# A change to a kernel

A Trainium2 kernel in raw Bass for eight cores. Each change is traced through the code before it is run; then its result is given, and at the end why.

## The inputs

The reference program's inputs, by name, type and shape, before any split over the cores:

~~~text
L0_attn_hidden_states: float32 [2, 512, 512]
L0_attn_w_qa: float32 [512, 192]
L0_attn_g_qa: float32 [192]
L0_attn_w_qb: float32 [192, 6144]
L0_attn_w_kva: float32 [512, 128]
L0_attn_g_kva: float32 [64]
L0_attn_w_kvb: float32 [64, 8192]
L0_attn_w_o: float32 [4096, 512]
L0_ffn_lora_A: float32 [8, 16, 512]
L0_ffn_lora_B: float32 [8, 512, 16]
L0_ffn_W: float32 [512, 512]
L0_ffn_bias: float32 [512]
L0_ffn_lora_weights: float32 [8]
L0_c: float32 [2, 512]
L0_wmod: float32 [512, 3072]
~~~

## The kernel

This version passes the check below. Parts that the changes do not touch are left out, as marked.

~~~python
from contextlib import ExitStack
import numpy as np
import concourse.bass as bass
from concourse import mybir
CORES = 8
B, S, H = 2, 512, 512
NH = 32
QR, KVR, RD, ND, VD = 192, 64, 64, 128, 128
P = 128
KT = S // P
HC = H // P
QRB = QR - P
LAT = QR + KVR + RD
WQ_COLS = QR + KVR
GH = 4
G = NH // GH
SECTIONS = 6
SCALING = (ND + RD) ** -0.5
EPS_LN, EPS_RMS = 1e-5, 1e-6
SHIFT_A, SCALE_A, GATE_A, SHIFT_B, SCALE_B, GATE_B = range(SECTIONS)
WARM_UP = 16
KEEP_WARM = 3
KEEP_WARM_EARLY = 3
KEEP_WARM_LATE = 5
PIECES = (slice(0, H // 2), slice(H // 2, 3 * H // 4), slice(3 * H // 4, H))
T_LAG = 3
WO_LAG = 7
O_LAG = 10
PROBS = 6
RAW_WQ = 3
WO_RING = 6
W_RING = 4
EARLY_ABSORB = 4
ABSORBED_IN = {3: 4, 5: 5, 11: 6, 15: 7}
GATE_A_AT, GATE_B_AT = 6, 19
GATE_STEPS = (7, 10, 14), (20, 22, 27)
SUM_AT = {GATE_A: 0, SHIFT_B: 1, GATE_B: 2, SCALE_B: 0}
SUMMED_IN = {GATE_A: (1, 2, 3, 4), SHIFT_B: (10, 11, 11, 12), GATE_B: (15, 15, 18, 18), SCALE_B: (23, 26, 30, 31)}
def build(nc, x, c_col, w_lat, g_lat_q, g_lat_k, wq_pack, rope_pack, wv_pack, wo_pack, w_mod, w_mod_a,
# ... lines 40 to 42 left out
    ALU = mybir.AluOpType
    ACT = mybir.ActivationFunctionType
    AX_X = mybir.AxisListType.X
    ctx = ExitStack()
    with ctx:
        def sb(name, shape, dt=fp32, where=ctx):
            return where.enter_context(nc.sbuf_tensor(name, shape, dt))
        def sem(name):
            return ctx.enter_context(nc.semaphore(name))
# ... lines 52 to 55 left out
        gq = sb("gq", [P, 2])
        gk = sb("gk", [P, KVR])
        bias_b = sb("bias_b", [P, H])
        c_in = sb("c_in", [P, HC])
# ... lines 60 to 79 left out
        qb_lo = sb("qb_lo", [P, P], f32r)
        wq_in = sb("wq_in", [P, RAW_WQ, GH, WQ_COLS])
        rope_in = sb("rope_in", [P, RAW_WQ, 2, GH, RD])
        wh = sb("wh", [P, W_RING, 2, GH, P], f32r)
        wl = sb("wl", [P, W_RING, GH, P], f32r)
        first = ExitStack()
# ... lines 86 to 88 left out
        w_l = sb("w_l", [P, HC, LAT], where=first)
        kp = sb("kp", [P, KT, P], where=first)
        k_raw = sb("k_raw", [P, KT, RD], where=first)
        k_rot = sb("k_rot", [P, KT, RD], where=first)
        sq_k = sb("sq_k", [P, KT, KVR], where=first)
        first.close()
        pt_hi = sb("pt_hi", [P, 2, KT, GH, P], f32r)
        pt_lo = sb("pt_lo", [P, 2, KT, GH, P], f32r)
        q_tok = sb("q_tok", [P, 2 * P])
        ssq = sb("ssq", [P, 1 + KT])
        nrm = sb("nrm", [P, 1 + KT])
        rms = sb("rms", [P, 1 + KT])
        qs = sb("qs", [P, GH, P])
        q_sin = sb("q_sin", [P, GH, RD])
# ... lines 103 to 127 left out
        late.close()
        probs = sb("probs", [P, PROBS, S])
        ps = [ctx.enter_context(nc.psum_tensor(f"ps{i}", [P, S], fp32)) for i in range(8)]
        s_bank, t_bank, pv_bank, q_bank, v_bank, o_bank = ps[0:2], ps[2:4], ps[4], ps[5], ps[6], ps[7]
        turn_bank, q_lat_bank, silu_bank = ps[0:4], ps[4], ps[5]
        kv_bank, kt_bank = ps[6:8], ps[0:2]
        ld_c, ld_ident, ld_lat, ld_rope, ld_gain, ld_bias, ld_lora, ld_ffn, stored = (
            sem(n) for n in ("ld_c", "ld_ident", "ld_lat", "ld_rope", "ld_gain", "ld_bias", "ld_lora", "ld_ffn", "stored"))
        ld_x = [sem(f"ld_x{t}") for t in range(KT)]
        ld_mod = [[sem(f"ld_mod{s}_{k}") for k in range(HC)] for s in range(SECTIONS)]
        ld_wq, ld_rw, ld_wvo = ([sem(f"{n}{g}") for g in range(G)] for n in ("ld_wq", "ld_rw", "ld_wvo"))
        dve_step, pool_step = sem("dve_step"), sem("pool_step")
        ones_ready, e_ready, silu_ready, shift_ready, var_ready, sd_ready, xn_act, xn_dve, turned, diag_ready, mod_ready = (
            sem(n) for n in ("ones_ready", "e_ready", "silu_ready", "shift_ready", "var_ready", "sd_ready", "xn_act", "xn_dve",
                             "turned", "diag_ready", "mod_ready"))
        silu_rows, h_ready = (sem(n) for n in ("silu_rows", "h_ready"))
        q_lat_done, kv_done, q_squared, k_squared, q_nrm, k_nrm, q_tok_ready, kp_ready, kc_ready = (
            sem(n) for n in ("q_lat_done", "kv_done", "q_squared", "k_squared", "q_nrm", "k_nrm",
                             "q_tok_ready", "kp_ready", "kc_ready"))
        k_rope_copied, k_roped = (sem(n) for n in ("k_rope_copied", "k_roped"))
        q_lat_turned, k_turned, qlat_hi, qlat_lo, kt_hi_ready, kt_lo_ready = (
            sem(n) for n in ("q_lat_turned", "k_turned", "qlat_hi", "qlat_lo", "kt_hi_ready", "kt_lo_ready"))
        absorbed, w_hi_ready, w_lo_ready, rope_hi_ready, rope_lo_ready = (
            sem(n) for n in ("absorbed", "w_hi_ready", "w_lo_ready", "rope_hi_ready", "rope_lo_ready"))
        q_done, q_copied, q_roped, qt_done, q_hi_ready, q_lo_ready = (
            sem(n) for n in ("q_done", "q_copied", "q_roped", "qt_done", "q_hi_ready", "q_lo_ready"))
        s_done, max_ready, exp_done, rec_ready, normed, normed_dve, t_done, t_hi_ready, t_lo_ready = (
            sem(n) for n in ("s_done", "max_ready", "exp_done", "rec_ready", "normed", "normed_dve", "t_done", "t_hi_ready",
                             "t_lo_ready"))
        pv_done, x_ready, v_done, v_hi_ready, v_lo_ready, wo_hi_ready, wo_lo_ready, o_done = (
            sem(n) for n in ("pv_done", "x_ready", "v_done", "v_hi_ready", "v_lo_ready", "wo_hi_ready", "wo_lo_ready",
                             "o_done"))
        chunk_summed = sem("chunk_summed")
        mod2_ready = sem("mod2_ready")
        o_half, w_ffn_gated = sem("o_half"), sem("w_ffn_gated")
        wo_lo_dve, gate_size = sem("wo_lo_dve"), sem("gate_size")
        pv_half, mod_summed, mod_used, extra_copied, gate_abs, gate_ready, lora_b_ready = (
            sem(n) for n in ("pv_half", "mod_summed", "mod_used", "extra_copied", "gate_abs", "gate_ready",
                             "lora_b_ready"))
        x2_ready, var2_ready, sd2_ready, xn2_ready, turned2, h2_act, h2_dve, lora_done, lora_ready, xb_ready = (
            sem(n) for n in ("x2_ready", "var2_ready", "sd2_ready", "xn2_ready", "turned2", "h2_act", "h2_dve",
                             "lora_done", "lora_ready", "xb_ready"))
        ffn_done, y_ready = sem("ffn_done"), sem("y_ready")
        block = ctx.enter_context(nc.Block())
        def slots():
            return range(NH)
        def tokens(t):
            return x_own[:, :] if t == 0 else x_rest[:, t - 1, :]
        def group_in(g):
            return g if 0 <= g < G else None
        def absorb_bank(g):
            return (t_bank[0], t_bank[1], o_bank, v_bank)[g] if g < EARLY_ABSORB else v_bank
        def key_half(k):
            tiles = slice(2 * k, 2 * k + 2)
            return tiles, slice(2 * k * P, 2 * (k + 1) * P), kv_bank[k][:, 0:2 * P].rearrange("p (t d) -> p t d", d=P)
        def copied_before(i):
            return 2 if GATE_B_AT < i else 0
        def on_vector(i):
            return i >= WO_LAG and i % GH == GH - 1
        def split_on_vector(m):
            return m in (NH - 5, NH - 3, NH - 1)
        def wo_split_by(m):
            before = sum(split_on_vector(n) for n in range(m + 1))
            return (wo_lo_dve, before) if split_on_vector(m) else (wo_lo_ready, m + 1 - before)
        def ffn_bank(k):
            return (t_bank[1], pv_bank, v_bank)[k][:, 0:PIECES[k].stop - PIECES[k].start]
        def queries_by(g):
            return g + 2 if g >= 0 else 0
        def query_part(g, half):
            heads = slice(2 * half, 2 * half + 2) if g == 0 else slice(0, GH)
            return (half + 1 if g == 0 else queries_by(g), heads, slice(heads.start * P, heads.stop * P),
                    q_lat_bank if g == 0 and half else q_bank)
        def values_of(g):
            return v_hi[:, g % 2, :], v_lo[:, g % 2, :]
        def normed_by(i):
            before = sum(on_vector(n) for n in range(i + 1))
            return (normed_dve, before) if on_vector(i) else (normed, i + 1 - before)
        def wait_count(eng, semaphore, count):
            if count > 0:
                eng.wait_ge(semaphore, count)
        @block.sync
        def _(sp):
            def load_wq(g):
                if g >= RAW_WQ:
                    sp.wait_ge(absorbed, g - RAW_WQ + 1)
                    sp.wait_ge(rope_lo_ready, 2 * (g - RAW_WQ + 1))
                sp.dma_start(wq_in[:, g % RAW_WQ], wq_pack[g]).then_inc(ld_wq[g], 16)
                sp.dma_start(rope_in[:, g % RAW_WQ], rope_pack[g]).then_inc(ld_rw[g], 16)
            def load_wo(g):
                if g >= 2:
                    sp.wait_ge(v_done, g - 1)
                    sp.wait_ge(wo_lo_ready, GH * (g - 1))
                sp.dma_start(wv_in[:, g % 2], wv_pack[g]).then_inc(ld_wvo[g], 16)
                sp.dma_start(wo_in[:, g % 2], wo_pack[g]).then_inc(ld_wvo[g], 16)
            def load_mod(section, sections_before):
                wait_count(sp, mod_summed, sections_before)
                for k in range(HC):
                    sp.dma_start(wm[:, k, :], w_mod[section, :, k, :]).then_inc(ld_mod[section][k], 16)
            sp.dma_start(c_in[:, :], c_col).then_inc(ld_c, 16)
            sp.dma_start(x_own[:, :], x[0:P, :]).then_inc(ld_x[0], 16)
            sp.dma_start(ident[:, :], ident_in).then_inc(ld_ident, 16)
            for t in range(1, KT):
                sp.dma_start(x_rest[:, t - 1, :], x[t * P:(t + 1) * P, :]).then_inc(ld_x[t], 16)
            for c in range(HC):
                for place, section in enumerate((SCALE_A, SHIFT_A)):
                    sp.dma_start(wm_a[:, place, c, :], w_mod_a[place, c]).then_inc(ld_mod[section][c], 16)
                if c == 1:
                    sp.dma_start(w_l[:, :, :], w_lat).then_inc(ld_lat, 16)
            sp.dma_start(gq[:, :], g_lat_q).then_inc(ld_gain, 16)
            sp.dma_start(gk[:, :], g_lat_k.partition_broadcast(P)).then_inc(ld_gain, 16)
            sp.dma_start(ropek[:, :, :, :], rope_k).then_inc(ld_rope, 16)
            sp.dma_start(ropeq[:, :, :], rope_q).then_inc(ld_rope, 16)
            load_wq(0)
            load_wq(1)
            load_wq(2)
            load_wq(3)
            load_mod(GATE_A, 0)
            load_wq(4)
            load_wo(0)
            load_wo(1)
            for g in range(5, G):
                load_wq(g)
            for g in range(2, G):
                if g <= 4:
                    load_mod((SHIFT_B, GATE_B, SCALE_B)[g - 2], g - 1)
                load_wo(g)
                if g == 5:
                    sp.dma_start(bias_b[:, :], bias.partition_broadcast(P)).then_inc(ld_bias, 16)
                    sp.dma_start(lora_a_sb[:, :, :], lora_a).then_inc(ld_lora, 16)
                    sp.dma_start(lora_b_sb[:, :], lora_b).then_inc(ld_lora, 16)
                    sp.dma_start(lora_w_sb[:, :], lora_w).then_inc(ld_lora, 16)
                    sp.dma_start(w_ffn_sb[:, :, :], w_ffn).then_inc(ld_ffn, 16)
            for k, cols in enumerate(PIECES):
                sp.wait_ge(y_ready, k + 1)
                sp.dma_start(out[:, cols], y[:, cols]).then_inc(stored, 16)
            sp.wait_ge(stored, 16 * len(PIECES))
        @block.tensor
        def _(pe):
            mm = nc.tensor.matmul
            turn = nc.tensor.transpose
            def mod_columns(bank, col, place):
                for n in range(HC):
                    last = mm(bank[:, col + n:col + n + 1], mod_sum[:, place, n * P:(n + 1) * P], ones[:, 0:1],
                              start=True, stop=True)
                return last
            def mod_rows(bank, place):
                return mm(bank[:, :], ones[:, :], mod_sum[:, place, :], start=True, stop=True)
            def absorb(g):
                pe.wait_ge(ld_wq[g], 16)
                bank = absorb_bank(g)
                for h in range(GH):
                    mm(bank[:, h * P:h * P + KVR], wq_in[:, g % RAW_WQ, h, 0:P], wq_in[:, g % RAW_WQ, h, QR:WQ_COLS],
                       start=True, stop=True)
                for h in range(GH):
                    last = mm(bank[0:QRB, h * P + KVR:(h + 1) * P], wq_in[:, g % RAW_WQ, h, P:QR],
                              wq_in[:, g % RAW_WQ, h, QR:WQ_COLS], start=True, stop=True)
                last.then_inc(absorbed, 1)
            def query(g, half=0):
                _, heads, cols, bank = query_part(g, half)
                pe.wait_ge(w_hi_ready, 2 * (g + 1))
                pe.wait_ge(w_lo_ready, 2 * (g + 1))
                pe.wait_ge(rope_hi_ready, g + 1)
                pe.wait_ge(rope_lo_ready, 2 * (g + 1))
                if g == 0:
                    pe.wait_ge(qlat_hi, 2)
                    pe.wait_ge(qlat_lo, 2)
                else:
                    pe.wait_ge(q_lo_ready, queries_by(g - 1))
                hi_a = wh[:, g % W_RING, 0, heads].rearrange("p h d -> p (h d)")
                lo_a = wl[:, g % W_RING, heads].rearrange("p h d -> p (h d)")
                hi_lo_b = wh[:, g % W_RING, 1, heads].rearrange("p h d -> p (h d)")
                mm(bank[:, cols], qa_lo[:, :], hi_a, start=True, stop=False)
                mm(bank[:, cols], qa_hi[:, :], lo_a, start=False, stop=False)
# ... lines 301 to 303 left out
            def turn_query(g, half=0):
                count, heads, _, bank = query_part(g, half)
                pe.wait_ge(q_roped, count)
                for h in range(heads.start, heads.stop):
                    last = turn(bank[:, h * P:(h + 1) * P], qs[:, h, :], ident[:, :])
                last.then_inc(qt_done, 1)
            def keep_warm(count, bank=o_bank):
                for _ in range(count):
                    mm(bank[:, 0:P], ones[:, :], ones[:, :], start=True, stop=True)
            def turn_keys(k):
                pe.wait_ge(kp_ready, k + 1)
                pe.wait_ge(k_roped, k + 1)
                for t in range(2):
                    last = turn(kt_bank[k][:, t * P:(t + 1) * P], kp[:, 2 * k + t, :], ident[:, :])
                last.then_inc(k_turned, 1)
            pe.wait_ge(ones_ready, 1)
            keep_warm(WARM_UP)
            pe.wait_ge(ld_ident, 16)
            def turn_tokens(t):
                pe.wait_ge(xn_act if t < 2 else xn_dve, t + 1 if t < 2 else t - 1)
                for c in range(HC):
                    last = turn(turn_bank[c][:, t * P:(t + 1) * P], xn[:, t, c * P:(c + 1) * P], ident[:, :])
                last.then_inc(turned, 1)
            pe.wait_ge(diag_ready, HC)
            mm(silu_bank[:, :], ones[:, :], h_t[:, 0, :], start=True, stop=True).then_inc(silu_rows, 1)
            turn_tokens(0)
            for t in range(1, KT):
# ... lines 331 to 340 left out
            for c in range(HC):
                pe.wait_ge(h_ready, c + 1)
                last = mm(q_lat_bank[:, 0:QR], h_t[:, c, 0:P], w_l[:, c, 0:QR], start=(c == 0), stop=(c == HC - 1))
                if c == HC - 1:
# ... lines 345 to 382 left out
            def turn_probs(i):
                pe.wait_ge(*normed_by(i))
                if i == 1:
                    pe.wait_ge(w_lo_ready, 2 * 2)
                wait_count(pe, t_lo_ready, i - 1)
                for j in range(KT):
                    last = turn(t_bank[i % 2][:, j * P:(j + 1) * P], probs[:, i % PROBS, j * P:(j + 1) * P], ident[:, :])
                last.then_inc(t_done, 1)
            def weigh_latents(g, part):
                if part is pt_hi:
                    pe.wait_ge(t_hi_ready, GH * (g + 1))
                    if g == 0:
                        pe.wait_ge(kc_ready, 2)
                    wait_count(pe, x_ready, g)
                else:
                    pe.wait_ge(t_lo_ready, GH * (g + 1))
                for j in range(KT):
                    last = mm(pv_bank[:, :], kc[:, j, :], part[:, g % 2, j].rearrange("p h q -> p (h q)"),
                              start=(part is pt_hi and j == 0), stop=(part is pt_lo and j == KT - 1))
                last.then_inc(pv_half if part is pt_hi else pv_done, 1)
            def values(g):
                pe.wait_ge(ld_wvo[g], 32)
                pe.wait_ge(x_ready, g + 1)
                wait_count(pe, v_lo_ready, g)
                wait_count(pe, w_lo_ready, 2 * min(G, EARLY_ABSORB + g + 2))
                wait_count(pe, extra_copied, copied_before(GH * (g + 2) + 1))
                for h in range(GH):
                    cols = slice(h * P, (h + 1) * P)
                    last = mm(v_bank[:, cols], wv_in[:, g % 2, h, :], x_sb[:, cols], start=True, stop=True)
                last.then_inc(v_done, 1)
# ... lines 413 to 425 left out
            def project_last_group():
# ... lines 427 to 429 left out
                for k in range(2):
                    pe.wait_ge(exp_done, NH)
                    half = slice(k * H // 2, (k + 1) * H // 2)
                    for h in range(GH):
                        m = NH - GH + h
                        pe.wait_ge(*wo_split_by(m))
                        cols, r = slice(h * P, (h + 1) * P), m % WO_RING
                        bank = s_bank[k][:, 0:H // 2]
                        mm(bank, lo[:, cols], wo_hi[:, r, half], start=(h == 0), stop=False)
# ... lines 439 to 516 left out
        def _(dve):
            v = nc.vector
            chain = [0]
            def link(ins):
                chain[0] += 1
                ins.then_inc(dve_step, 1)
                dve.wait_ge(dve_step, chain[0])
            dve.wait_ge(ones_ready, 2)
            dve.wait_ge(e_ready, 1)
            link(v.tensor_scalar(e_col[:, :], e_col[:, :], 1.0, None, ALU.add))
            link(v.reciprocal(e_col[:, :], e_col[:, :]))
            v.tensor_tensor(s_col[:, :], c_in[:, :], e_col[:, :], ALU.mult).then_inc(silu_ready, 1)
            def sum_chunk(place, rows, k):
                total = mod_sum[:, place, :]
                if k == 0:
                    return v.tensor_scalar(total, rows, s_col[:, 0:1], None, ALU.mult)
                return v.scalar_tensor_tensor(total, rows, s_col[:, k:k + 1], total, ALU.mult, ALU.add)
            def norm_tokens(n):
                tiles = (range(1), range(1, KT))[n]
                for t in tiles:
                    dve.wait_ge(ld_x[t], 16)
                    last = v.bn_stats(stats[:, t, :], tokens(t))
                link(last)
                for t in tiles:
                    last = v.bn_aggr(mv[:, t, :], stats[:, t, :])
                last.then_inc(var_ready, 1)
            def norm_scales(n):
                part = (slice(0, 1), slice(1, KT))[n]
                dve.wait_ge(var_ready, n + 1)
                dve.wait_ge(sd_ready, n + 1)
                link(v.reciprocal(rs[:, part], sd[:, part]))
                v.scalar_tensor_tensor(shift[:, part], mv[:, part, 0], -1.0, rs[:, part], ALU.mult,
                                       ALU.mult).then_inc(shift_ready, 1)
# ... lines 550 to 554 left out
                                ALU.mult).then_inc(diag_ready, 1)
            norm_scales(0)
            norm_tokens(1)
            norm_scales(1)
            dve.wait_ge(shift_ready, 2)
            for t in range(2, KT):
                v.tensor_scalar(xn[:, t, :], tokens(t), mv[:, t, 0:1], rs[:, t:t + 1],
                                ALU.subtract, ALU.mult).then_inc(xn_dve, 1)
            dve.wait_ge(silu_rows, 1)
            for c in range(HC):
                for place, section in enumerate((SCALE_A, SHIFT_A)):
                    dve.wait_ge(ld_mod[section][c], 16)
                    v.tensor_tensor_reduce(wm_a[:, place, c, :], wm_a[:, place, c, :], silu_bank[:, :], 1.0, (1.0, 0.0)[place],
                                           ALU.mult, ALU.add, accum_out=mod_col[:, place, c:c + 1]).then_inc(mod_ready, 1)
            def absorbed_low(g):
                dve.wait_ge(w_hi_ready, 2 * (g + 1))
                bank = absorb_bank(g)
                parts = bank[:, :].rearrange("p (h a d) -> p a h d", a=2, d=KVR)
                v.tensor_tensor(wl[:, g % W_RING, :, 0:KVR], parts[:, 0], wh[:, g % W_RING, 0, :, 0:KVR].bitcast(fp32),
                                ALU.subtract).then_inc(w_lo_ready, 1)
                v.tensor_tensor(wh[QRB:P, g % W_RING, 1, :, 0:KVR], parts[0:QRB, 1],
                                wh[0:QRB, g % W_RING, 1, :, 0:KVR].bitcast(fp32), ALU.subtract).then_inc(w_lo_ready, 1)
            def rope_query(g, which=0):
                count, heads, cols, bank = query_part(g, which)
                dve.wait_ge(q_copied, count)
                raw = bank[:, cols].rearrange("p (h d) -> p h d", d=P)
                def by_head(table):
                    return table.unsqueeze(1).broadcast_to((P, heads.stop - heads.start, table.shape[1]))
                half = RD // 2
                v.tensor_tensor(q_sin[:, heads, 0:half], raw[:, :, KVR + half:P], by_head(ropeq[:, 1, 0:half]), ALU.mult)
                link(v.tensor_tensor(q_sin[:, heads, half:RD], raw[:, :, KVR:KVR + half], by_head(ropeq[:, 1, half:RD]),
                                     ALU.mult))
                link(v.tensor_tensor(raw[:, :, KVR:P], raw[:, :, KVR:P], by_head(ropeq[:, 0, :]), ALU.mult))
                v.tensor_tensor(qs[:, heads, KVR:P], raw[:, :, KVR:P], q_sin[:, heads, :], ALU.add).then_inc(q_roped, 1)
            def query_low(g, half=0):
                count, _, cols, bank = query_part(g, half)
                dve.wait_ge(q_hi_ready, count)
                v.tensor_tensor(q_lo[:, g % 2, cols], bank[:, cols], q_hi[:, g % 2, cols].bitcast(fp32),
                                ALU.subtract).then_inc(q_lo_ready, 1)
            def sum_sections(i):
                for n, (section, summed_in) in enumerate(SUMMED_IN.items()):
                    for k in range(HC):
                        if summed_in[k] != i:
                            continue
                        dve.wait_ge(ld_mod[section][k], 16)
                        if k == 0 and section == SCALE_B:
                            dve.wait_ge(gate_ready, 1)
                        if k > 0:
                            dve.wait_ge(chunk_summed, (HC - 1) * n + k)
                        sum_chunk(SUM_AT[section], wm[:, k, :], k).then_inc(chunk_summed if k < HC - 1 else mod_summed, 1)
            dve.wait_ge(q_nrm, 1)
            link(v.tensor_scalar(nrm[:, 0:1], nrm[:, 0:1], QR ** -0.5 / SCALING, EPS_RMS / SCALING, ALU.mult, ALU.add))
            link(v.reciprocal(rms[:, 0:1], nrm[:, 0:1]))
            v.tensor_scalar(q_tok[:, 0:QR], q_lat_bank[:, 0:QR], rms[:, 0:1], None, ALU.mult)
            v.tensor_scalar(q_tok[:, QR:2 * P], q_lat_bank[:, P:QR], rms[:, 0:1], None,
                            ALU.mult).then_inc(q_tok_ready, 1)
            def norm_keys(k):
                tiles, _, lat = key_half(k)
                sums = slice(1 + 2 * k, 3 + 2 * k)
                dve.wait_ge(k_nrm, k + 1)
                link(v.tensor_scalar(nrm[:, sums], nrm[:, sums], KVR ** -0.5, EPS_RMS, ALU.mult, ALU.add))
                link(v.reciprocal(rms[:, sums], nrm[:, sums]))
                for t in range(2):
                    last = v.scalar_tensor_tensor(kp[:, 2 * k + t, 0:KVR], lat[:, t, 0:KVR],
                                                  rms[:, 1 + 2 * k + t:2 + 2 * k + t], gk[:, :], ALU.mult, ALU.mult)
                last.then_inc(kp_ready, 1)
            def keys_low(k):
                _, keys, _ = key_half(k)
                dve.wait_ge(kt_hi_ready, k + 1)
                v.tensor_tensor(kt_lo[:, keys], kt_bank[k][:, 0:2 * P], kt_hi[:, keys].bitcast(fp32),
                                ALU.subtract).then_inc(kt_lo_ready, 1)
            dve.wait_ge(ld_rope, 32)
            norm_keys(0)
            absorbed_low(0)
            dve.wait_ge(qlat_hi, 2)
            for j, (hi, lo) in enumerate(((qa_hi, qa_lo), (qb_hi, qb_lo))):
                v.scalar_tensor_tensor(lo[:, :], q_bank[:, j * P:(j + 1) * P], gq[:, j:j + 1], hi[:, :].bitcast(fp32),
                                       ALU.mult, ALU.subtract).then_inc(qlat_lo, 1)
            norm_keys(1)
            rope_query(0, 0)
            keys_low(0)
            rope_query(0, 1)
            query_low(0, 0)
            keys_low(1)
            query_low(0, 1)
            def finish_gate(kind, step):
                gate, size = gates[:, kind, :], mod_sum[:, SUM_AT[(GATE_A, GATE_B)[kind]], :]
                if step == 0:
                    dve.wait_ge(gate_abs, kind + 1)
                    v.tensor_scalar(gate, (o_bank, v_bank)[kind][:, :], 0.0, 2.0, ALU.is_ge,
                                    ALU.mult).then_inc(extra_copied, 1)
                elif step == 1:
                    v.tensor_scalar(size, size, 0.25, None, ALU.max).then_inc(gate_size, 1)
                else:
                    dve.wait_ge(extra_copied, kind + 1)
                    dve.wait_ge(gate_size, kind + 1)
                    v.scalar_tensor_tensor(gate, gate, -1.0, size, ALU.add, ALU.mult).then_inc(gate_ready, 1)
            def finish_gates(i, steps):
                for kind in range(2):
                    for step in steps:
                        if GATE_STEPS[kind][step] == i:
                            finish_gate(kind, step)
            def normalise(i):
                b = i % PROBS
                dve.wait_ge(exp_done, i + 1)
                v.reciprocal(row_rec[:, b:b + 1], row_sum[:, b:b + 1]).then_inc(rec_ready, 1)
                if on_vector(i):
                    dve.wait_ge(rec_ready, i + 1)
                    v.tensor_scalar(probs[:, b, :], probs[:, b, :], row_rec[:, b:b + 1], None,
                                    ALU.mult).then_inc(normed_dve, 1)
            def probs_low(i):
                g, h = divmod(i, GH)
                dve.wait_ge(t_hi_ready, i + 1)
                v.tensor_tensor(pt_lo[:, g % 2, :, h, :], t_bank[i % 2][:, :].rearrange("p (j q) -> p j q", q=P),
                                pt_hi[:, g % 2, :, h, :].bitcast(fp32), ALU.subtract).then_inc(t_lo_ready, 1)
            def values_low(g):
                hi, lo = values_of(g)
                dve.wait_ge(v_hi_ready, g + 1)
                v.tensor_tensor(lo, v_bank[:, :], hi.bitcast(fp32), ALU.subtract).then_inc(v_lo_ready, 1)
            def wo_low(m):
                dve.wait_ge(wo_hi_ready, m + 1)
                v.tensor_tensor(wo_lo[:, m % WO_RING, :], wo_in[:, m // GH % 2, m % GH, :],
                                wo_hi[:, m % WO_RING, :].bitcast(fp32), ALU.subtract).then_inc(wo_lo_dve, 1)
            absorbed_low(1)
            for i in slots():
# ... lines 680 to 685 left out
                dve.wait_ge(s_done, i + 1)
                v.reduce_max(neg_max[:, i % PROBS:i % PROBS + 1], s_bank[i % 2][:, :], AX_X,
                             negate=True).then_inc(max_ready, 1)
                if r == 1 and group_in(g + 1):
# ... lines 690 to 713 left out
            dve.wait_ge(o_done, NH - GH)
            link(v.tensor_tensor(x2[:, :], o_bank[:, :], gates[:, 0, :], ALU.mult))
            link(v.tensor_tensor(x2[:, :], x2[:, :], x_own[:, :], ALU.add))
            halves = [slice(k * H // 2, (k + 1) * H // 2) for k in range(2)]
            for k, cols in enumerate(halves):
                dve.wait_ge(o_half, k + 1)
# ... lines 720 to 724 left out
                dve.wait_ge(dve_step, chain[0])
                v.tensor_tensor(x2[:, cols], x2[:, cols], y[:, cols], ALU.add).then_inc(x2_ready, 1)
            dve.wait_ge(x2_ready, 2)
            link(v.bn_stats(stats[:, 1, :], x2[:, halves[1]]))
            v.bn_aggr(mv[:, 0, :], stats[:, 0:2, :].rearrange("p k s -> p (k s)")).then_inc(var2_ready, 1)
            dve.wait_ge(sd2_ready, 1)
            link(v.reciprocal(rs[:, 0:1], sd[:, 0:1]))
            for k in range(2):
                cols = slice(k * H // 2, (k + 1) * H // 2)
                v.tensor_scalar(xn2[:, cols], x2[:, cols], mv[:, 0, 0:1], rs[:, 0:1], ALU.subtract,
                                ALU.mult).then_inc(xn2_ready, 1)
            dve.wait_ge(turned2, 1)
            dve.wait_ge(mod2_ready, 2)
            for c in range(2):
                v.tensor_scalar(h2[:, c, :], s_bank[0][:, c * P:(c + 1) * P], mod_col[:, 2, c:c + 1],
                                mod_col[:, 3, c:c + 1], ALU.mult, ALU.add).then_inc(h2_dve, 1)
            dve.wait_ge(gate_ready, 2)
            dve.wait_ge(lora_b_ready, 1)
            v.tensor_tensor(lora_b_sb[:, :], lora_b_sb[:, :], gates[:, 1, :], ALU.mult).then_inc(lora_b_ready, 1)
            dve.wait_ge(xb_ready, 1)
            for k, cols in enumerate(PIECES):
                dve.wait_ge(ffn_done, k + 1)
                v.tensor_tensor(y[:, cols], ffn_bank(k), x2[:, cols], ALU.add).then_inc(y_ready, 1)
        @block.scalar
        def _(act):
# ... lines 750 to 752 left out
            def deviations(n):
                part = (slice(0, 1), slice(1, KT))[n]
                act.wait_ge(var_ready, n + 1)
                a.activation(sd[:, part], mv[:, part, 1], ACT.Sqrt, bias=eps_ln[:, :]).then_inc(sd_ready, 1)
            def norm_tile(n):
                act.wait_ge(shift_ready, n + 1)
                a.activation(xn[:, n, :], tokens(n), ACT.Identity, scale=rs[:, n:n + 1],
                             bias=shift[:, n:n + 1]).then_inc(xn_act, 1)
# ... lines 761 to 765 left out
            for c in range(HC):
                act.wait_ge(mod_ready, 2 * (c + 1))
                a.activation(h_t[:, c, :], turn_bank[c][:, :], ACT.Identity, scale=mod_col[:, 0, c:c + 1],
                             bias=mod_col[:, 1, c:c + 1]).then_inc(h_ready, 1)
            def rope_high(g):
                act.wait_ge(ld_rw[g], 16)
                wait_count(act, q_done, queries_by(g - W_RING))
                a.activation(wh[:, g % W_RING, :, :, KVR:P], rope_in[:, g % RAW_WQ], ACT.Copy).then_inc(rope_hi_ready, 1)
            def absorbed_high(g):
                act.wait_ge(absorbed, g + 1)
                wait_count(act, q_done, queries_by(g - W_RING))
                bank = absorb_bank(g)
                parts = bank[:, :].rearrange("p (h a d) -> p a h d", a=2, d=KVR)
                a.activation(wh[:, g % W_RING, 0, :, 0:KVR], parts[:, 0], ACT.Copy).then_inc(w_hi_ready, 1)
                a.activation(wh[0:QRB, g % W_RING, 1, :, 0:KVR], parts[0:QRB, 1], ACT.Copy).then_inc(w_hi_ready, 1)
            def copy_query(g, half=0):
                count, heads, cols, bank = query_part(g, half)
                act.wait_ge(q_done, count)
                wait_count(act, qt_done, queries_by(g - 1))
                a.activation(qs[:, heads, 0:KVR], bank[:, cols].rearrange("p (h d) -> p h d", d=P)[:, :, 0:KVR],
                             ACT.Copy).then_inc(q_copied, 1)
            def query_high(g, half=0):
                count, _, cols, bank = query_part(g, half)
                act.wait_ge(qt_done, count)
                wait_count(act, s_done, GH * (g - 1))
                a.activation(q_hi[:, g % 2, cols], bank[:, cols], ACT.Copy).then_inc(q_hi_ready, 1)
            act.wait_ge(q_lat_done, 1)
            a.activation(kp[:, 0:2, :].rearrange("p t d -> p (t d)")[:, 0:QR], q_lat_bank[:, 0:QR], ACT.Square, accum_out=ssq[:, 0:1]).then_inc(q_squared, 1)
            act.wait_ge(q_squared, 1)
            a.activation(nrm[:, 0:1], ssq[:, 0:1], ACT.Sqrt).then_inc(q_nrm, 1)
            def square_keys(k):
                tiles, _, lat = key_half(k)
                sums = slice(1 + 2 * k, 3 + 2 * k)
                act.wait_ge(kv_done, k + 1)
                a.activation(k_raw[:, tiles, :], lat[:, :, KVR:P], ACT.Copy).then_inc(k_rope_copied, 1)
                for t in range(2):
                    col = 1 + 2 * k + t
                    a.activation(sq_k[:, 2 * k + t, :], lat[:, t, 0:KVR], ACT.Square,
                                 accum_out=ssq[:, col:col + 1]).then_inc(k_squared, 1)
                act.wait_ge(k_squared, 2 * (k + 1))
                a.activation(nrm[:, sums], ssq[:, sums], ACT.Sqrt).then_inc(k_nrm, 1)
            def keys_high(k):
                _, keys, _ = key_half(k)
                act.wait_ge(k_turned, k + 1)
                a.activation(kt_hi[:, keys], kt_bank[k][:, 0:2 * P], ACT.Copy).then_inc(kt_hi_ready, 1)
            rope_high(0)
            square_keys(0)
            absorbed_high(0)
            act.wait_ge(ld_gain, 32)
            act.wait_ge(q_lat_turned, 1)
            for j, hi in enumerate((qa_hi, qb_hi)):
                a.activation(hi[:, :], q_bank[:, j * P:(j + 1) * P], ACT.Identity,
                             scale=gq[:, j:j + 1]).then_inc(qlat_hi, 1)
            square_keys(1)
            copy_query(0, 0)
            copy_query(0, 1)
            keys_high(0)
            rope_high(1)
            query_high(0, 0)
            keys_high(1)
            query_high(0, 1)
            absorbed_high(1)
            a.activation(table[:, :], gq[:, 0:1], ACT.Exp)
            def split_wo(m):
                if m % GH == 0:
                    act.wait_ge(ld_wvo[m // GH], 32)
                wait_count(act, o_done, m - WO_RING + 1)
                a.activation(wo_hi[:, m % WO_RING, :], wo_in[:, m // GH % 2, m % GH, :], ACT.Copy).then_inc(wo_hi_ready, 1)
            def copy_weighed(g):
                act.wait_ge(pv_done, g + 1)
                wait_count(act, v_done, g)
                a.activation(x_sb[:, :], pv_bank[:, :], ACT.Copy).then_inc(x_ready, 1)
            def values_high(g):
                act.wait_ge(v_done, g + 1)
                wait_count(act, o_done, GH * (g - 1))
                a.activation(values_of(g)[0], v_bank[:, :], ACT.Copy).then_inc(v_hi_ready, 1)
            def probs_high(i):
                g, h = divmod(i, GH)
                act.wait_ge(t_done, i + 1)
                if h == 0:
                    wait_count(act, pv_done, g - 1)
                a.activation(pt_hi[:, g % 2, :, h, :], t_bank[i % 2][:, :].rearrange("p (j q) -> p j q", q=P),
                             ACT.Copy).then_inc(t_hi_ready, 1)
            for i in slots():
# ... lines 850 to 862 left out
                a.activation(probs[:, i % PROBS, :], s_bank[i % 2][:, :], ACT.Exp,
                             bias=neg_max[:, i % PROBS:i % PROBS + 1],
                             accum_out=row_sum[:, i % PROBS:i % PROBS + 1]).then_inc(exp_done, 1)
                if r == 0 and group_in(g + 1):
                    copy_query(g + 1)
                if i + 2 in (2, 3):
                    rope_high(i + 2)
                    absorbed_high(i + 2)
                if r == 2 and group_in(g + 1):
                    query_high(g + 1)
                if i + 1 in ABSORBED_IN:
                    rope_high(ABSORBED_IN[i + 1])
                if i in (GATE_A_AT, GATE_B_AT):
                    kind = (GATE_A_AT, GATE_B_AT).index(i)
# ... lines 877 to 891 left out
            split_wo(NH - 1)
            a.activation(table[:, :], ssq[:, 0:1], ACT.Sqrt)
            act.wait_ge(var2_ready, 1)
            a.activation(sd[:, 0:1], mv[:, 0, 1:2], ACT.Sqrt, bias=eps_ln[:, :]).then_inc(sd2_ready, 1)
            act.wait_ge(mod_used, 3)
            a.activation(mod_col[:, 2, :], v_bank[:, 0:HC], ACT.Identity, bias=ones[:, 0:1]).then_inc(mod2_ready, 1)
# ... lines 898 to 906 left out
        def _(pool):
            gp = nc.gpsimd
            chain = [0]
            def link(ins):
                chain[0] += 1
                ins.then_inc(pool_step, 1)
                pool.wait_ge(pool_step, chain[0])
            gp.memset(ones[:, :], 1.0).then_inc(ones_ready, 1)
            gp.memset(eps_ln[:, :], EPS_LN).then_inc(ones_ready, 1)
            def rope_low(g):
                pool.wait_ge(rope_hi_ready, g + 1)
                raw = rope_in[:, g % RAW_WQ]
                gp.tensor_tensor(wl[:, g % W_RING, :, KVR:P], raw[:, 0], wh[:, g % W_RING, 0, :, KVR:P].bitcast(fp32),
                                 ALU.subtract).then_inc(rope_lo_ready, 1)
                pool.wait_ge(rope_lo_ready, 2 * g + 1)
                gp.tensor_tensor(wh[QRB:P, g % W_RING, 1, :, KVR:P], raw[QRB:P, 1],
                                 wh[QRB:P, g % W_RING, 1, :, KVR:P].bitcast(fp32), ALU.subtract).then_inc(rope_lo_ready, 1)
                pool.wait_ge(rope_lo_ready, 2 * g + 2)
            def rope_keys(k):
                tiles, _, _ = key_half(k)
                half = RD // 2
                pool.wait_ge(k_rope_copied, k + 1)
                gp.tensor_tensor(kp[:, tiles, KVR:P], k_raw[:, tiles, :], ropek[:, 0, tiles, :], ALU.mult)
                gp.tensor_tensor(k_rot[:, tiles, 0:half], k_raw[:, tiles, half:RD], ropek[:, 1, tiles, 0:half], ALU.mult)
                link(gp.tensor_tensor(k_rot[:, tiles, half:RD], k_raw[:, tiles, 0:half], ropek[:, 1, tiles, half:RD],
                                      ALU.mult))
                gp.tensor_tensor(kp[:, tiles, KVR:P], kp[:, tiles, KVR:P], k_rot[:, tiles, :],
                                 ALU.add).then_inc(k_roped, 1)
            rope_low(0)
            pool.wait_ge(ld_rope, 32)
            rope_keys(0)
            rope_keys(1)
            rope_low(1)
            pool.wait_ge(kp_ready, 2)
            gp.tensor_copy(kc[:, :, 0:KVR], kp[:, :, 0:KVR]).then_inc(kc_ready, 1)
            pool.wait_ge(kc_ready, 1)
            gp.tensor_tensor(kc[:, :, KVR:P], kp[:, :, 0:KVR], kc[:, :, 0:KVR].bitcast(fp32),
                             ALU.subtract).then_inc(kc_ready, 1)
            def wo_low(m):
                pool.wait_ge(wo_hi_ready, m + 1)
                gp.tensor_tensor(wo_lo[:, m % WO_RING, :], wo_in[:, m // GH % 2, m % GH, :],
                                 wo_hi[:, m % WO_RING, :].bitcast(fp32), ALU.subtract).then_inc(wo_lo_ready, 1)
            for i in slots():
                g, r = divmod(i, GH)
                n = i - 1
                if n >= 0 and not on_vector(n):
                    pool.wait_ge(rec_ready, n + 1)
                    gp.tensor_tensor(probs[:, n % PROBS, :], probs[:, n % PROBS, :],
                                     row_rec[:, n % PROBS:n % PROBS + 1].broadcast_to((P, S)),
                                     ALU.mult).then_inc(normed, 1)
# ... lines 957 to 962 left out
            for m in range(NH - WO_LAG, NH):
                if not split_on_vector(m):
                    wo_low(m)
            pool.wait_ge(gate_ready, 2)
            pool.wait_ge(ld_bias, 16)
            link(gp.tensor_tensor(bias_b[:, :], bias_b[:, :], gates[:, 1, :], ALU.mult))
            pool.wait_ge(ld_ffn, 16)
            for c in range(HC):
                gp.tensor_tensor(w_ffn_sb[:, c, :], w_ffn_sb[:, c, :], gates[:, 1, :], ALU.mult).then_inc(w_ffn_gated, 1)
            pool.wait_ge(xn2_ready, 2)
            gp.tensor_tensor(x2[:, :], x2[:, :], bias_b[:, :], ALU.add).then_inc(xb_ready, 1)
def rope_tables():
    exponent = np.arange(0, RD, 2, dtype=np.float32) / np.float32(RD)
    inv_freq = np.float32(1.0) / np.power(10000.0, exponent.astype(np.float64)).astype(np.float32)
    angle = np.outer(np.arange(S, dtype=np.float32), inv_freq).astype(np.float32).astype(np.float64)
    cos = np.concatenate([np.cos(angle)] * 2, -1)
    sin = np.concatenate([-np.sin(angle), np.sin(angle)], -1)
    return np.stack([cos, sin]).reshape(2, KT, P, RD).transpose(2, 0, 1, 3).astype(np.float32)
def kernel(**inputs):
# ... lines 982 to 984 left out
    def by_partition(w):
        return w.reshape(-1, P, w.shape[-1]).swapaxes(0, 1)
# ... lines 987 to 995 left out
    shared = {
        "w_lat": by_partition(np.concatenate([a["attn_w_qa"], a["attn_w_kva"]], 1)),
        "g_lat_q": np.stack([g_qa[:P], np.tile(g_qa[P:], 2)], 1),
        "g_lat_k": a["attn_g_kva"],
        "wq_pack": np.concatenate([nope_t, w_k_t], -1),
        "rope_pack": rope,
        "wv_pack": w_v,
        "wo_pack": a["attn_w_o"].reshape(G, GH, VD, H).swapaxes(1, 2),
# ... lines 1004 to 1011 left out
    }
    names = ["x", "c_col", "w_lat", "g_lat_q", "g_lat_k", "wq_pack", "rope_pack", "wv_pack", "wo_pack", "w_mod", "w_mod_a",
             "lora_a", "lora_b", "lora_w", "w_ffn", "bias", "ident_in", "rope_q", "rope_k"]
    tables = rope_tables()
    tiles = a["attn_hidden_states"].reshape(B, KT, P, H)
    in_maps = []
    for core in range(CORES):
        b, own = divmod(core, KT)
        order = [own] + [t for t in range(KT) if t != own]
        each = {
            "x": tiles[b, order].reshape(S, H),
            "c_col": a["c"][b].reshape(HC, P).T,
            "rope_q": tables[:, :, own],
# ... lines 1025 to 1029 left out
    args = [nc.dram_tensor(name, value.shape, mybir.dt.from_np(value.dtype), kind="ExternalInput").ap()
            for name, value in in_maps[0].items()]
    out = nc.dram_tensor("out", (P, H), mybir.dt.float32, kind="ExternalOutput").ap()
# ... lines 1033 to 1036 left out
~~~

## The check

Each version is built for the chip and then run in the instruction-level simulator with its race detector on. The run must end, and the outputs must be finite and agree with the reference within bounds. A version can fail by a data race, a semaphore race, a deadlock, NaN or inf, wrong values, a read of memory that it has not written, or a refusal by the build. The simulator fills memory that was never written with NaN and refuses most reads of bytes that still belong to an earlier tile.

## Change 1, to the kernel above

~~~diff
--- before.py
+++ after.py
@@ -140,7 +140,7 @@
         ones_ready, e_ready, silu_ready, shift_ready, var_ready, sd_ready, xn_act, xn_dve, turned, diag_ready, mod_ready = (
             sem(n) for n in ("ones_ready", "e_ready", "silu_ready", "shift_ready", "var_ready", "sd_ready", "xn_act", "xn_dve",
                              "turned", "diag_ready", "mod_ready"))
-        silu_rows, h_ready = (sem(n) for n in ("silu_rows", "h_ready"))
+        silu_rows, h_ready, k_summed = (sem(n) for n in ("silu_rows", "h_ready", "k_summed"))
         q_lat_done, kv_done, q_squared, k_squared, q_nrm, k_nrm, q_tok_ready, kp_ready, kc_ready = (
             sem(n) for n in ("q_lat_done", "kv_done", "q_squared", "k_squared", "q_nrm", "k_nrm",
                              "q_tok_ready", "kp_ready", "kc_ready"))
@@ -211,8 +211,8 @@
                 if g >= RAW_WQ:
                     sp.wait_ge(absorbed, g - RAW_WQ + 1)
                     sp.wait_ge(rope_lo_ready, 2 * (g - RAW_WQ + 1))
+                sp.dma_start(rope_in[:, g % RAW_WQ], rope_pack[g]).then_inc(ld_rw[g], 16)
                 sp.dma_start(wq_in[:, g % RAW_WQ], wq_pack[g]).then_inc(ld_wq[g], 16)
-                sp.dma_start(rope_in[:, g % RAW_WQ], rope_pack[g]).then_inc(ld_rw[g], 16)
             def load_wo(g):
                 if g >= 2:
                     sp.wait_ge(v_done, g - 1)
@@ -234,10 +234,10 @@
                 if c == 1:
                     sp.dma_start(w_l[:, :, :], w_lat).then_inc(ld_lat, 16)
             sp.dma_start(gq[:, :], g_lat_q).then_inc(ld_gain, 16)
+            load_wq(0)
             sp.dma_start(gk[:, :], g_lat_k.partition_broadcast(P)).then_inc(ld_gain, 16)
             sp.dma_start(ropek[:, :, :, :], rope_k).then_inc(ld_rope, 16)
             sp.dma_start(ropeq[:, :, :], rope_q).then_inc(ld_rope, 16)
-            load_wq(0)
             load_wq(1)
             load_wq(2)
             load_wq(3)
@@ -567,11 +567,12 @@
                     v.tensor_tensor_reduce(wm_a[:, place, c, :], wm_a[:, place, c, :], silu_bank[:, :], 1.0, (1.0, 0.0)[place],
                                            ALU.mult, ALU.add, accum_out=mod_col[:, place, c:c + 1]).then_inc(mod_ready, 1)
             def absorbed_low(g):
-                dve.wait_ge(w_hi_ready, 2 * (g + 1))
+                dve.wait_ge(w_hi_ready, 2 * g + 1)
                 bank = absorb_bank(g)
                 parts = bank[:, :].rearrange("p (h a d) -> p a h d", a=2, d=KVR)
                 v.tensor_tensor(wl[:, g % W_RING, :, 0:KVR], parts[:, 0], wh[:, g % W_RING, 0, :, 0:KVR].bitcast(fp32),
                                 ALU.subtract).then_inc(w_lo_ready, 1)
+                dve.wait_ge(w_hi_ready, 2 * (g + 1))
                 v.tensor_tensor(wh[QRB:P, g % W_RING, 1, :, 0:KVR], parts[0:QRB, 1],
                                 wh[0:QRB, g % W_RING, 1, :, 0:KVR].bitcast(fp32), ALU.subtract).then_inc(w_lo_ready, 1)
             def rope_query(g, which=0):
@@ -608,29 +609,29 @@
             v.tensor_scalar(q_tok[:, 0:QR], q_lat_bank[:, 0:QR], rms[:, 0:1], None, ALU.mult)
             v.tensor_scalar(q_tok[:, QR:2 * P], q_lat_bank[:, P:QR], rms[:, 0:1], None,
                             ALU.mult).then_inc(q_tok_ready, 1)
-            def norm_keys(k):
-                tiles, _, lat = key_half(k)
-                sums = slice(1 + 2 * k, 3 + 2 * k)
-                dve.wait_ge(k_nrm, k + 1)
-                link(v.tensor_scalar(nrm[:, sums], nrm[:, sums], KVR ** -0.5, EPS_RMS, ALU.mult, ALU.add))
-                link(v.reciprocal(rms[:, sums], nrm[:, sums]))
-                for t in range(2):
-                    last = v.scalar_tensor_tensor(kp[:, 2 * k + t, 0:KVR], lat[:, t, 0:KVR],
-                                                  rms[:, 1 + 2 * k + t:2 + 2 * k + t], gk[:, :], ALU.mult, ALU.mult)
-                last.then_inc(kp_ready, 1)
+            def norm_keys():
+                dve.wait_ge(k_nrm, 1)
+                link(v.tensor_scalar(nrm[:, 1:], nrm[:, 1:], KVR ** -0.5, EPS_RMS, ALU.mult, ALU.add))
+                link(v.reciprocal(rms[:, 1:], nrm[:, 1:]))
+                for t in range(KT):
+                    last = v.scalar_tensor_tensor(kp[:, t, 0:KVR], key_half(t // 2)[2][:, t % 2, 0:KVR],
+                                                  rms[:, 1 + t:2 + t], gk[:, :], ALU.mult, ALU.mult)
+                    if t % 2:
+                        last.then_inc(kp_ready, 1)
             def keys_low(k):
                 _, keys, _ = key_half(k)
                 dve.wait_ge(kt_hi_ready, k + 1)
                 v.tensor_tensor(kt_lo[:, keys], kt_bank[k][:, 0:2 * P], kt_hi[:, keys].bitcast(fp32),
                                 ALU.subtract).then_inc(kt_lo_ready, 1)
-            dve.wait_ge(ld_rope, 32)
-            norm_keys(0)
+            dve.wait_ge(k_squared, 2)
+            v.reduce_sum(ssq[:, 1:], sq_k[:, :, :], AX_X).then_inc(k_summed, 1)
             absorbed_low(0)
             dve.wait_ge(qlat_hi, 2)
             for j, (hi, lo) in enumerate(((qa_hi, qa_lo), (qb_hi, qb_lo))):
                 v.scalar_tensor_tensor(lo[:, :], q_bank[:, j * P:(j + 1) * P], gq[:, j:j + 1], hi[:, :].bitcast(fp32),
                                        ALU.mult, ALU.subtract).then_inc(qlat_lo, 1)
-            norm_keys(1)
+            norm_keys()
+            dve.wait_ge(ld_rope, 32)
             rope_query(0, 0)
             keys_low(0)
             rope_query(0, 1)
@@ -795,28 +796,23 @@
             a.activation(nrm[:, 0:1], ssq[:, 0:1], ACT.Sqrt).then_inc(q_nrm, 1)
             def square_keys(k):
                 tiles, _, lat = key_half(k)
-                sums = slice(1 + 2 * k, 3 + 2 * k)
                 act.wait_ge(kv_done, k + 1)
                 a.activation(k_raw[:, tiles, :], lat[:, :, KVR:P], ACT.Copy).then_inc(k_rope_copied, 1)
-                for t in range(2):
-                    col = 1 + 2 * k + t
-                    a.activation(sq_k[:, 2 * k + t, :], lat[:, t, 0:KVR], ACT.Square,
-                                 accum_out=ssq[:, col:col + 1]).then_inc(k_squared, 1)
-                act.wait_ge(k_squared, 2 * (k + 1))
-                a.activation(nrm[:, sums], ssq[:, sums], ACT.Sqrt).then_inc(k_nrm, 1)
+                a.activation(sq_k[:, tiles, :], lat[:, :, 0:KVR], ACT.Square).then_inc(k_squared, 1)
             def keys_high(k):
                 _, keys, _ = key_half(k)
                 act.wait_ge(k_turned, k + 1)
                 a.activation(kt_hi[:, keys], kt_bank[k][:, 0:2 * P], ACT.Copy).then_inc(kt_hi_ready, 1)
-            rope_high(0)
             square_keys(0)
+            square_keys(1)
+            act.wait_ge(k_summed, 1)
+            a.activation(nrm[:, 1:], ssq[:, 1:], ACT.Sqrt).then_inc(k_nrm, 1)
             absorbed_high(0)
             act.wait_ge(ld_gain, 32)
             act.wait_ge(q_lat_turned, 1)
             for j, hi in enumerate((qa_hi, qb_hi)):
                 a.activation(hi[:, :], q_bank[:, j * P:(j + 1) * P], ACT.Identity,
                              scale=gq[:, j:j + 1]).then_inc(qlat_hi, 1)
-            square_keys(1)
             copy_query(0, 0)
             copy_query(0, 1)
             keys_high(0)
@@ -932,6 +928,8 @@
                                       ALU.mult))
                 gp.tensor_tensor(kp[:, tiles, KVR:P], kp[:, tiles, KVR:P], k_rot[:, tiles, :],
                                  ALU.add).then_inc(k_roped, 1)
+            pool.wait_ge(ld_rw[0], 16)
+            gp.tensor_copy(wh[:, 0, :, :, KVR:P], rope_in[:, 0]).then_inc(rope_hi_ready, 1)
             rope_low(0)
             pool.wait_ge(ld_rope, 32)
             rope_keys(0)
~~~

### Trace

1. Hunks, in the diff's order.
- New semaphore `k_summed`.
- `load_wq`: the `rope_in` load now precedes the `wq_in` load. Semaphores `ld_rw`, `ld_wq`.
- SP: `load_wq(0)` moves ahead of the `gk`, `ropek` and `ropeq` loads.
- `absorbed_low(g)`: first wait drops from `2 * (g + 1)` to `2 * g + 1`; the old count is now waited before the second subtraction. Touches the absorb bank, `wh`, `wl`.
- `norm_keys` becomes one call over four tiles: `nrm`, `rms`, `kp`, `kv_bank`, `kp_ready`. DVE gains `reduce_sum` into `ssq[:, 1:]`. The `ld_rope` wait moves to just before `rope_query(0, 0)`.
- ACT: `square_keys` has no accumulator, both calls are early, one Sqrt covers both halves, and `rope_high(0)` is gone.
- Pool: the `rope_in[:, 0]` copy into `wh[:, 0, :, :, KVR:P]`, incrementing `rope_hi_ready`.

2. Load order. Slot 0 of `wq_in` and `rope_in` has no earlier user, and the g = 0 load has no wait. For g = 3 both waits (`absorbed` 1, `rope_lo_ready` 2) still precede both DMAs. Each DMA has its own semaphore, so swapping them changes no count.

3. Does moving `ld_rope` uncover `gk`? `norm_keys()` on DVE reads `gk[:, :]`. It follows `dve.wait_ge(qlat_hi, 2)`, and ACT issues those increments only after `act.wait_ge(ld_gain, 32)`, which is both gain loads in full. That also covers `gq` in the low parts. `ropeq` is first read in `rope_query(0, 0)`, after `dve.wait_ge(ld_rope, 32)`. Both reads are covered.

4. Key sums. ACT increments `k_squared` once per half, final value 2. DVE waits for 2, so all of `sq_k` [P, 4, 64] is written. The X reduction gives [P, 4], and `ssq[:, 1:]` is [P, 4]. ACT waits `k_summed` 1 and writes `nrm[:, 1:]`; DVE waits `k_nrm` 1. Column 0 of `ssq` and `nrm` is not touched. The arithmetic stays sqrt(sum) * KVR ** -0.5 + eps.

5. `norm_keys` loop. t = 0 and 1 use `key_half(0)` tiles 0 and 1, and `kp_ready` becomes 1 after t = 1; t = 2 and 3 use `kv_bank[1]`, and it becomes 2. `rms` columns are 1..4. `link` follows both preparatory operations. The q scratch in `kp[:, 0:2]` was finished at `act.wait_ge(q_squared, 1)`, before ACT's first key copy. That copy releases Pool's `kp` writes too, so no scratch write lands late.

6. Can ACT and DVE block each other? ACT reaches both squares with `kv_done` 1 and 2, then waits on DVE's sum; DVE needs only `k_squared` 2, having already issued `q_tok_ready`. `absorbed_high(0)` comes after. A cycle would need the PE to hold the second `kv_done` behind `w_hi_ready` or `qlat_hi`. Those PE lines are left out, so no cycle is shown; the operands of that product do not need either.

7. Moved rope split. Pool waits `ld_rw[0]`, copies [P, 2, 4, 64] in SBUF, and `rope_low(0)` waits `rope_hi_ready` 1. Pool may write this kind of tile: it already does so for `kc`. Could ACT's `rope_high(1)` meet that wait instead? It follows `copy_query(0, 0)`, which waits `q_done` 1. The PE's `query(0)` needs `rope_lo_ready` 2, which Pool increments only after its own wait. So the second increment is ordered behind the first, and the semaphore has no race. `wh` columns KVR:P are disjoint from ACT's absorbed columns.

8. `absorbed_low`, g = 0. ACT issues two reads of one bank:
`a.activation(wh[:, g % W_RING, 0, :, 0:KVR], parts[:, 0], ACT.Copy).then_inc(w_hi_ready, 1)`
`a.activation(wh[0:QRB, g % W_RING, 1, :, 0:KVR], parts[0:QRB, 1], ACT.Copy).then_inc(w_hi_ready, 1)`
After the first, `w_hi_ready` is 1. DVE now passes `2 * 0 + 1` = 1 and reads `parts[:, 0]` of `t_bank[0]` = `ps[2]`, all 128 partitions. ACT's second read is of the same `ps[2]`, partitions 0..63. The SBUF side is sound: the DVE input `wh[..., 0, :, 0:KVR]` was finished by the first copy.

9. Are those two PSUM reads ordered by anything? ACT does not wait on `w_lo_ready` between its copies. DVE's wait for `w_hi_ready` 2 now comes after its first subtraction. Each tile is 512 fp32, a whole 2 KiB bank, and columns interleave by 64 inside it. The Trainium skill's PSUM page states that two different engines on one bank and 32-partition quadrant collide even on disjoint columns and even when both only read; it names ScalarE read against VectorE read. Quadrants 0 and 1 are shared here.

10. Is it reachable at g = 0? DVE may be waiting at 1 when the first copy finishes, and ACT's second copy is next in its queue. Nothing separates them. For g = 1 the threshold is 3 on `ps[3]`; for g = 2 it is 5 on `o_bank` = `ps[7]`; for g = 7 it is 15 on `v_bank`. The same gap occurs each time. The old wait of 2, 4, ... kept ACT wholly ahead of DVE.

11. Do other printed pairs overlap reads of a bank in this way? `qlat_lo` waits `qlat_hi` 2 before either subtraction, `rope_query` waits `q_copied`, the exponent waits are partly left out, and `finish_gate` waits `gate_abs`. The printed pattern is serial per bank, so step 8 creates a new kind of overlap.

12. The moved rope split, the key sums and the gain reads close. The remaining fault is the unordered ACT and DVE access to one PSUM bank, first met at `absorbed_low(0)` on `ps[2]`. Values would stay right in a model without collisions, so the doubt lies in whether the check treats a read against a read as a conflict. The forecast is a report of a PSUM bank conflict.

Verdict before the run: it fails with a data race (chance of passing: 33 in 100).

### Result

The version failed with a data race.

~~~text
PsumBankConflict: PSUM bank conflict (core 0): DVE READ(ps2) and the earlier Activation READ(ps2) both use PSUM bank 2, partitions 0-31, and nothing orders them: the earlier instruction is Activation instruction #18 and engine DVE is only synchronized with Activation instructions through #17.
Prior Instruction I-1756 : ACT Activation out=[dt.float32r@wh_set+512:[[4096, 64], [128, 4], [1, 64]]] in=[dt.float32@ps2_set+64:[[512, 64], [128, 4], [1, 64]], 0, 1, 0] func=ActivationFunctionType.Copy  update:S[w_hi_ready]++1
Current Instruction I-1266 : DVE TensorTensor wait:S[w_hi_ready]>=1 out=[dt.float32r@wl_set:[[2048, 128], [128, 4], [1, 64]]] in=[dt.float32@ps2_set:[[512, 128], [128, 4], [1, 64]], dt.float32@wh_set:[[4096, 128], [128, 4], [1, 64]]] op=AluOpType.subtract  update:S[w_lo_ready]++1
~~~

## Trying a fix

Steps 8 to 10 found this fault. DVE TensorTensor I-1266 waits for `w_hi_ready` >= 1, so it is ordered behind Activation instruction #17 only, while I-1756, which is #18, still reads `ps2`. The repair must restore 2 * (g + 1) before the first subtraction.

~~~diff
--- before.py
+++ after.py
@@ -568,10 +568,9 @@
                                            ALU.mult, ALU.add, accum_out=mod_col[:, place, c:c + 1]).then_inc(mod_ready, 1)
             def absorbed_low(g):
-                dve.wait_ge(w_hi_ready, 2 * g + 1)
+                dve.wait_ge(w_hi_ready, 2 * (g + 1))
                 bank = absorb_bank(g)
                 parts = bank[:, :].rearrange("p (h a d) -> p a h d", a=2, d=KVR)
                 v.tensor_tensor(wl[:, g % W_RING, :, 0:KVR], parts[:, 0], wh[:, g % W_RING, 0, :, 0:KVR].bitcast(fp32),
-                                ALU.subtract).then_inc(w_lo_ready, 1)
-                dve.wait_ge(w_hi_ready, 2 * (g + 1))
+                                 ALU.subtract).then_inc(w_lo_ready, 1)
                 v.tensor_tensor(wh[QRB:P, g % W_RING, 1, :, 0:KVR], parts[0:QRB, 1],
                                 wh[0:QRB, g % W_RING, 1, :, 0:KVR].bitcast(fp32), ALU.subtract).then_inc(w_lo_ready, 1)
~~~

With the full count before the first subtraction, both ACT copies of a group have ended before DVE reads the bank, for every g. No semaphore total changes. The remaining risk is a second fault behind this one: Pool now makes the first rope copy, the four key tiles share one normalisation, and the left-out PE lines may hold `kv_done` 2 behind something that ACT now issues later. The printed waits cover the rest. Chance of passing: 77 in 100.

The patched version passed the check.

The run confirms that the restored count cures the fault: both ACT copies of a group end before DVE reads the bank. It is one run in the simulator, and the patched version was not run on a chip. The patch gives up the overlap of DVE's first subtraction with ACT's second copy. The try's "must restore" is too strong: the fault needs only some wait that orders ACT's second copy and that subtraction, in either direction. The restored count is the one that was run. The forecast's risk about `kv_done` 2 rested on left-out PE lines. All groups share `absorbed_low(g)`, so the printed code shows no other place to mend.

## Why change 1 failed

The rule that decides the case, from the Trainium skill's PSUM page, is that two different engines must not access one bank and 32-partition quadrant at once, reads against reads included. Before the change, `dve.wait_ge(w_hi_ready, 2 * (g + 1))` stood ahead of both subtractions and protected them.

On a chip, harm comes whenever the two reads overlap. The page reports `PSUM_COLLISION`, status 1004 and mostly wrong data for colliding readers.

The trace in hindsight. The forecast was right. Steps 8 to 10 decided it and hold. Step 12's doubt, "whether the check treats a read against a read as a conflict", is settled: it does. Step 6 rested on left-out PE lines, and its "the operands of that product do not need either" was a guess. The patched version keeps the moved key sums and rope split and ran to the end, so no deadlock arose there in the simulator. The message names the conflict on `ps2` alone; the later groups in step 10 follow from the code.

To carry over. When a wait is lowered so that one engine can access a PSUM bank before another engine's last read or write of that bank has ended, check whether the two accesses share a 32-partition quadrant. Disjoint columns and read-only access do not make the overlap safe.
